# A change to a kernel

A Trainium2 kernel in raw Bass. Each change is traced through the code before it is run; then its result is given, and at the end why.

## The inputs

From the reference program:

~~~python
kernel_name = 'mk_xattn_seq_d1_seqx_r2_f32fa6'
~~~

The reference program's inputs, by name, type and shape:

~~~text
x: float32 [2, 2048, 640]
ctx_768: float32 [2, 128, 384]
L0_xattn_Wq: float32 [640, 640]
L0_xattn_Wk: float32 [384, 640]
L0_xattn_Wv: float32 [384, 640]
L0_xattn_Wq_ca: float32 [4, 640]
L0_xattn_Wk_ca: float32 [384, 640]
L0_xattn_Wv_ca: float32 [384, 640]
L0_xattn_Wout: float32 [640, 640]
L0_xattn_b_out: float32 [640]
~~~

## The kernel

This version passes the check below. Parts that the changes do not touch are left out, as marked.

~~~python
import numpy as np
import concourse.bass as bass
from concourse import mybir
from contextlib import ExitStack
F32, F32R = mybir.dt.float32, mybir.dt.float32r
ALU, ACT, AX = mybir.AluOpType, mybir.ActivationFunctionType, mybir.AxisListType
P = 128
B, S, H = 2, 2048, 640
NH, D = 8, 80
CAD = 384
NT = 4
NK = P - NT
SCALE = float(D) ** -0.5
TILES = S // P
KT = H // P
CT = CAD // P
SETS, R = 2, 4
BANK = 512
SLOTS = 32
HALF = H // 2
GROUPS = TILES // 2
G2 = 2 * P
YW = (NT - 1) * NH
YC = 2 * YW + 1
CW = 2 * NK + NH * NT
STRIDE = 1096
MMW = KT * STRIDE
QUADS = SETS * TILES
EW = R * CAD
E_BUFS, HI_BUFS, LO_BUFS = 3, 3, 2
X_BUFS = 3
UNITS = 2 * CT
# ... lines 33 to 39 stand in the diff
RIGHT = ({2: (4,), 3: (4, 5)}, {3: (6,), 4: (6, 7)})
def head_pieces():
    return [[(h, max(h * D, j * P) - j * P, min((h + 1) * D, (j + 1) * P) - j * P) for h in range(NH)
             if h * D < (j + 1) * P and (h + 1) * D > j * P] for j in range(KT)]
def head_strips(pieces):
    before = [max([h * D - j * P for j in range(KT) for p in pieces[j] if p[0] == h] + [0]) for h in range(NH)]
    after = [max(P - D - (h * D - j * P) for j in range(KT) for p in pieces[j] if p[0] == h) for h in range(NH)]
    at = [before[0]]
    for h in range(1, NH):
        at.append(at[-1] + D + max(after[h - 1], before[h]))
    return at, at[-1] + D + max(after[NH - 1], 0)
def gather_pairs():
    index = np.linspace(0, CAD - 1, S).astype(np.int64)
    assert (index == (np.arange(S) * (CAD - 1)) // (S - 1)).all()
# ... lines 54 to 59 left out
def mm_at(j, k):
    if k == 0:
        return j * STRIDE, CW
    width = [3 * NK + YW * (len(y_left(a, j)) + len(y_right(a, j))) for a in range(2)]
# ... lines 64 to 66 left out
def s_at(j, h):
    k = 1 + h // 3 if h < 6 else 0
    at = mm_at(j, k)[0] + (YW * len(y_left(k - 1, j)) if k else 0)
    return at + (h % 3 if k else h - 6) * NK
def part_order():
    last = [(TILES - 2, 0), (TILES - 2, 1), (TILES - 1, 0), (TILES - 2, 2), (TILES - 1, 1), (TILES - 1, 2)]
# ... lines 73 to 79 stand in the diff
    ctx = ExitStack()
    with ctx:
        def sb(name, shape, dt=F32):
            return ctx.enter_context(nc.sbuf_tensor(name, shape, dt))
        def sem(name):
            return ctx.enter_context(nc.semaphore(name))
# ... lines 86 to 89 left out
        with nc.sbuf_tensor("sel_f", [P, len(pairs), P], F32) as sel_f:
            pass
        sel = sb("sel", [P, len(pairs), P], F32R)
        with nc.sbuf_tensor("wv_in", [P, 2, CT, H], F32) as wv_in:
            pass
        wo_hi = sb("wo_hi", [P, KT, H], F32R)
        with nc.sbuf_tensor("wo_in", [P, KT, H], F32) as wo_in:
            pass
        wo_lo = sb("wo_lo", [P, KT, H], F32R)
        v_tok = sb("v_tok", [P, B, H])
        vs_hi = sb("vs_hi", [P, strip_w], F32R)
        vs_lo = sb("vs_lo", [P, strip_w], F32R)
        with nc.sbuf_tensor("e_hi", [P, HI_BUFS, EW], F32R) as e_hi, nc.sbuf_tensor("vcab", [3 * NH * NT, H], F32R) as vcab:
            pass
        mm_hi = sb("mm_hi", [P, MMW], F32R)
        with (nc.sbuf_tensor("e_lo", [P, LO_BUFS, EW], F32R) as e_lo, nc.sbuf_tensor("e2nd", [P, EW], F32) as e2nd,
              nc.sbuf_tensor("ns0", [P, 2, CAD], F32) as ns0):
            pass
        mm_lo = sb("mm_lo", [P, MMW], F32R)
        xin = sb("xin", [P, X_BUFS, H])
        ctxT = sb("ctxT", [P, CT, B, P])
        with nc.sbuf_tensor("kT", [P, NH, B * P], F32) as kT:
            pass
# ... lines 113 to 119 left out
        caT = sb("caT", [P, CT, B, NT])
# ... lines 121 to 133 left out
        with nc.sbuf_tensor("xTr", [P, H], F32) as xTr:
            pass
        e2 = sb("e2", [P, CT * NH, NT])
        p2 = sb("p2", [P, CT, NH * NT])
        p2s = sb("p2s", [P, CT, 3, NH * NT], F32R)
        p2c = sb("p2c", [NH * NT, BANK])
        with nc.sbuf_tensor("ctx_tok", [P, B, CAD], F32) as ctx_tok:
# ... lines 141 to 146 stand in the diff
              nc.sbuf_tensor("tmp_rest", [P, H - 2 * NH * YW + H], F32), nc.sbuf_tensor("bias", [P, H], F32) as bias):
            pass
        xT_hi = sb("xT_hi", [P, 2, KT, P], F32R)
        xT_lo = sb("xT_lo", [P, 2, KT, P], F32R)
        with nc.sbuf_tensor("wqT", [P, NH, H], F32) as wqT:
            with nc.sbuf_tensor("raw1", [P, KT * SETS, R, P], F32) as raw1:
                pass
            with (nc.sbuf_tensor("wk_in", [P, 2, CT, H], F32) as wk_in,
                  nc.sbuf_tensor("wq_in", [P, KT, H], F32) as wq_in, nc.sbuf_tensor("wqca_in", [NT, H], F32) as wqca_in,
                  nc.sbuf_tensor("v_ca", [B * NT, H], F32) as v_ca):
                pass
        with (nc.sbuf_tensor("pT_hi", [P, NH, G2], F32R) as pT_hi, nc.sbuf_tensor("pT_lo", [P, NH, G2], F32R) as pT_lo,
              nc.sbuf_tensor("oT_hi", [P, KT, G2], F32R) as oT_hi, nc.sbuf_tensor("oT_lo", [P, KT, G2], F32R) as oT_lo,
              nc.sbuf_tensor("res", [P, 2, H], F32) as res, nc.sbuf_tensor("exT", [P, NH, G2], F32) as exT):
            pass
        gT = sb("gT", [P, SETS, S], F32R)
        ybuf = sb("ybuf", [P, TILES, 3 * NH // 2, YC], F32R)
        aTs = sb("aTs", [P, SETS, R, CAD], F32R)
        PS = ctx.enter_context(nc.psum_tensor("PS", [P, 8, BANK], F32))
        def flat(first, banks=2):
            return PS[:, first:first + banks, :].rearrange("p b n -> p (b n)")
# ... lines 168 to 173 left out
        def s_ps(T, h):
            k = 1 + h // 3 if h < 6 else 0
            at = (2 * YW + h % 3 * NK) if k else (h - 6) * NK
            return PS[:, slot(T, k), at:at + NK]
        def g_ps(T):
            return PS[:, slot(T, 0), 2 * NK:CW].rearrange("p (h t) -> p h t", h=NH)
        def y_ps(T, k):
            at = slot(T, k) * BANK
            w = 2 * YW + 3 * NK
            return PS[:, :, :].rearrange("p b n -> p (b n)")[:, at:at + 2 * w].rearrange("p (a n) -> p a n", a=2)[:, :, 0:2 * YW]\
                .rearrange("p a (h d) -> p a h d", h=2)
        def y_to(i, k, lo):
            at = lo * (YW + 1)
            return ybuf[:, i].rearrange("p (a q t) d -> p q a t d", a=2, t=3)[:, k - 1, :, 1:3, at:at + YW]
        def y_of(i, h):
            m = h // 2
            rows = ybuf[:, i].rearrange("p k d -> p (k d)")
# ... lines 191 to 197 left out
        def mm_two(half, j, h):
            at, step = s_at(j, h), s_at(j, h + 1) - s_at(j, h)
            return half[:, at:at + 2 * step].rearrange("p (r k) -> p r k", r=2)[:, :, 0:NK]
        def mm_heads(half, j, k):
            at = s_at(j, (6, 0, 3)[k])
            n = 2 if k == 0 else 3
            return half[:, at:at + n * NK].rearrange("p (h k) -> p h k", h=n)
        def mm_g(half):
            return half[:, :].rearrange("p (j n) -> p j n", j=KT)[:, :, 2 * NK:CW]
        def y_runs(j):
            runs = []
            for k in range(2):
                at, w = mm_at(j, k + 1)
# ... lines 211 to 216 left out
        def strip(half, j, h):
            at = strip_at[h] - (h * D - j * P)
            return half[:, at:at + P]
# ... lines 220 to 235 left out
        raw_kept = nc.dram_tensor("raw_kept", (P, KT * NH, P), F32, kind="Internal").ap()
        ex_kept = nc.dram_tensor("ex_kept", (B, TILES, P, NH * P), F32, kind="Internal").ap()
        p2_kept = nc.dram_tensor("p2_kept", (B, NH * NT, S), F32, kind="Internal").ap()
        ident0, ident_made, mask_made, sel_made, vs_zero = sem("ident0"), sem("ident_made"), sem("mask_made"), sem("sel_made"), sem("vs_zero")
        dve_zero, ex_zero, aTs_zero = sem("dve_zero"), sem("ex_zero"), sem("aTs_zero")
        wqca_in_s, ctx_in_s, wk_in_s, wkca_in_s, wv_in_s, wout_in_s = (sem("wqca_loaded"), sem("ctx_loaded"), [sem("wk_loaded0"), sem("wk_loaded1"), sem("wk_loaded2")], sem("wkca_loaded"), sem("wv_loaded"),
                                                            sem("wout_loaded"))
        wq_in_s = [sem("wq_loaded0"), sem("wq_loaded1")]
        bias_in = sem("bias_loaded")
        wca_ps, wca_made, ctxT_ps, ctxT_made, caT_made = sem("wca_ps"), sem("wca_made"), sem("ctxT_ps"), sem("ctxT_made"), sem("caT_made")
        kT_ps, kT_made, wqT_ps, wqT_made = sem("kT_ps"), sem("kT_made"), sem("wqT_ps"), sem("wqT_made")
        raw_ps, raw1_made, mmh_made, mml_made, ca0_made = sem("raw_ps"), sem("raw1_made"), sem("mmh_made"), sem("mml_made"), sem("ca0_made")
        v_ps, v_made, vca_in = sem("v_ps"), sem("v_made"), sem("vca_in")
        vsh_made, vsl_made, woh_made, wo_made = sem("vsh_made"), sem("vsl_made"), sem("woh_made"), sem("wo_made")
        wd_made, wdh_made, wdl_made, mmgh_made, mmy_made = sem("wd_made"), sem("wdh_made"), sem("wdl_made"), sem("mmgh_made"), sem("mmy_made")
        x_in = [sem("x_in0"), sem("x_in1"), sem("x_in2")]
        xTr_made, xTh_made, xTl_made = sem("xTr_made"), sem("xTh_made"), sem("xTl_made")
        sc_ps, neg_made, exp_made, yh_made, yl_made = sem("sc_ps"), sem("neg_made"), sem("exp_made"), sem("yh_made"), sem("yl_made")
        gsh_made, gs_made, gT_ps, gT_made = sem("gsh_made"), sem("gs_made"), sem("gT_ps"), sem("gT_made")
        rinv_made, norm_made = sem("rinv_made"), sem("norm_made")
        ex_out, ex_in = [sem("ex_out0"), sem("ex_out1")], [sem("ex_in0"), sem("ex_in1")]
        ones_made, aTm_zero, aTm_ps, aTm_made, ash_made, as_made = (sem("ones_made"), sem("aTm_zero"), sem("aTm_ps"), sem("aTm_made"),
                                                                    sem("ash_made"), sem("as_made"))
        mx_ps, mx_made, m14_made, mraw_made, asm_made = sem("mx_ps"), sem("mx_made"), sem("m14_made"), sem("mraw_made"), sem("asm_made")
        rowmask_zero, rowmask_made = sem("rowmask_zero"), sem("rowmask_made")
        aT_ps, aTa_made, aTd_made = sem("aT_ps"), sem("aTa_made"), sem("aTd_made")
        sT_ps, e_made, eha_made, ehd_made, elo_made, pv_done = (sem("sT_ps"), sem("e_made"), sem("eha_made"), sem("ehd_made"),
                                                                sem("elo_made"), sem("pv_done"))
        acc_done, ehalf_made = sem("acc_done"), sem("ehalf_made")
        nsa_made, nsd_made, nT_ps, rl_made, tmp_made, s2_made = (sem("nsa_made"), sem("nsd_made"), sem("nT_ps"), sem("rl_made"),
                                                                 sem("tmp_made"), sem("s2_made"))
        m2_made, s2d_made, e2_made, l2_made, r2_made, p2_made = (sem("m2_made"), sem("s2d_made"), sem("e2_made"), sem("l2_made"),
                                                                 sem("r2_made"), sem("p2_made"))
# ... lines 269 to 276 stand in the diff
        stored = [sem("stored0"), sem("stored1")]
        block = ctx.enter_context(nc.Block())
        x_rows = x.rearrange("b s n -> (b s) n")
        out_rows = out.rearrange("b s n -> (b s) n")
        @block.sync
        def _(sp):
            def load_x(u):
# ... lines 284 to 287 left out
                blocks = x_rows[row:row + P, :].rearrange("(i t) (j q k) -> q t j i k", i=4, j=KT, q=4)
                for q in range(4):
                    to = x_slot(u)[q * 32:(q + 1) * 32, :].rearrange("t (j i k) -> t j i k", j=KT, i=4)
                    sp.dma_start(to, blocks[q]).then_inc(x_in[u % X_BUFS], 16)
# ... lines 292 to 306 left out
            for j in range(KT):
                sp.wait_ge(raw1_made, 4 * (j + 1))
                sp.dma_start(raw_kept[:, j * NH:(j + 1) * NH, :], raw1[:, 2 * j:2 * j + 2].rearrange("p n r k -> p (n r) k")).then_inc(raw_out, 16)
            sp.wait_ge(v_made, 3)
            sp.dma_start(wo_in[:, :, :], wout.rearrange("(j p) n -> p j n", p=P)).then_inc(wout_in_s, 16)
            for b in range(B):
                sp.dma_start(v_tok[NK:P, b, :], v_ca[b * NT:(b + 1) * NT, :]).then_inc(vca_in, 16)
            for b in range(B):
# ... lines 315 to 331 left out
                sp.wait_ge(vca_in, B * 16)
                sp.wait_ge(vcab_zero, b + 1)
                sp.wait_ge(vsl_made, (b + 1) * NH)
                for m, half in enumerate((vs_hi, vs_hi, vs_lo)):
                    for h in range(NH):
                        sp.dma_start(vcab[(m * NH + h) * NT:(m * NH + h + 1) * NT, h * D:(h + 1) * D].bitcast(F32),
                                     half[NK:P, strip_at[h]:strip_at[h] + D].bitcast(F32)).then_inc(vcab_loaded, 16)
                def load_blocks(i):
                    for q in range(4):
                        sp.dma_start(ex[q * 32:(q + 1) * 32, i % 2].rearrange("t h (i k) -> t h i k", i=4),
                                     ex_kept[b, i].rearrange("(i t) (h q k) -> q t h i k", i=4, h=NH, q=4)[q]).then_inc(ex_in[i % 2], 16)
                def image_rows(g):
                    n = next(n for n, (i0, i1) in enumerate(CHUNKS) if i0 <= 2 * g < i1)
                    sp.wait_ge(p2c_out, (b * len(CHUNKS) + n + 1) * 16)
                    sp.wait_ge(exT_made, b * (TILES - OWN) + 2 * g)
                    sp.dma_start(exT[NK:P, :, :], p2_kept[b, :, g * G2:(g + 1) * G2].rearrange("(h t) n -> t h n", t=NT)).then_inc(image_in, 16)
                def keep_image(n):
                    i0, i1 = CHUNKS[n]
                    sp.wait_ge(p2c_made, b * len(CHUNKS) + n + 1)
                    sp.dma_start(p2_kept[b, :, i0 * P:i1 * P], p2c[:, 0:(i1 - i0) * P]).then_inc(p2c_out, 16)
                def store(i):
# ... lines 353 to 355 left out
                    if i + X_BUFS < TILES or b + 1 < B:
                        load_x(x_use(b, 1, i) + X_BUFS)
                for i in range(OWN):
                    sp.wait_ge(pT_ps, OWN * b + i + 1)
                    load_blocks(OWN + i)
# ... lines 361 to 388 stand in the diff
            sp.wait_ge(last_out, B * 16)
            sp.wait_ge(p2c_out, B * len(CHUNKS) * 16)
        @block.gpsimd
        def _(pool):
            nc.gpsimd.memset(one[:, :], 1.0).then_inc(ident0, 1)
# ... lines 394 to 407 left out
            for n, (i, c) in enumerate(pairs):
                base = (CAD - 1) * P * i - (S - 1) * P * c
                nc.gpsimd.affine_select(out=sel_f[:, n, :], in_=sel_f[:, n, :], compare_op=ALU.is_ge, fill=0.0, base=base,
                                        pattern=[[CAD - 1, P]], channel_multiplier=-(S - 1)).then_inc(sel_made, 1)
            pool.wait_ge(sel_made, 1 + len(pairs))
            for n, (i, c) in enumerate(pairs):
                base = (CAD - 1) * P * i - (S - 1) * P * c
                nc.gpsimd.affine_select(out=sel_f[:, n, :], in_=sel_f[:, n, :], compare_op=ALU.is_gt, fill=0.0,
                                        base=(S - 1) - base, pattern=[[-(CAD - 1), P]],
# ... lines 417 to 422 left out
            def g_columns(b):
# ... lines 424 to 426 left out
                nc.gpsimd.tensor_tensor(mm_g(mm_lo), wca[:, :, :, :].rearrange("p j h t -> p j (h t)"), mm_g(mm_hi).bitcast(F32),
# ... lines 428 to 453 left out
            def normalise(b, i):
                T = b * TILES + i
                pool.wait_ge(rinv_made, T + 1)
                nc.gpsimd.tensor_tensor(ex[:, i % 2, :, 0:NK], ex[:, i % 2, :, 0:NK],
                                        rinv[:, i % 2, :].unsqueeze(2).broadcast_to([P, NH, NK]), ALU.mult).then_inc(norm_made, 1)
# ... lines 459 to 464 left out
            nc.gpsimd.memset(ex[:, :, :, NK:P], 0.0).then_inc(ex_zero, 1)
            pool.wait_ge(raw1_made, 4 * KT)
            nc.gpsimd.tensor_tensor(ca1[:, :, :], raw1[:, :, :, NK:P].rearrange("p n r t -> p (n r) t"), ones([P, KT * SETS * R, NT], 1),
                                    ALU.mult).then_inc(ca1_made, 1)
            pool.wait_ge(ca1_made, 1)
            pool.wait_ge(raw_out, KT * 16)
            pool.wait_ge(vca_in, B * 16)
            z_rows = ybuf[:, :, :, :].rearrange("p i (m t) d -> p i m t d", t=3)
            nc.gpsimd.memset(z_rows[:, :, :, 0, :].bitcast(F32), 0.0).then_inc(z_made, 1)
            nc.gpsimd.memset(aTs[:, 0].bitcast(F32), 0.0).then_inc(aTs_zero, 1)
            for b in range(B):
                normalise(b, 0)
                if b:
                    pool.wait_ge(oT_ps, b * GROUPS * KT)
                    for u in range(2):
                        pool.wait_ge(stored[u], b * GROUPS * 16)
                    nc.gpsimd.memset(z_rows[:, 0:KEEP, :, 0, :].bitcast(F32), 0.0).then_inc(z_made, 1)
# ... lines 482 to 484 left out
                if b == 0:
                    pool.wait_ge(sel_made, 1 + 2 * len(pairs))
                    nc.gpsimd.tensor_tensor(sel[:, :, :], sel_f[:, :, :], ones([P, len(pairs), P], 1), ALU.mult).then_inc(sel_r, 1)
# ... lines 488 to 498 left out
                nc.gpsimd.memset(vcab[:, :].bitcast(F32), 0.0).then_inc(vcab_zero, 1)
# ... lines 500 to 505 left out
                nc.gpsimd.tensor_tensor(last_ex().rearrange("p (h k) -> p h k", h=NH)[:, :, 0:NK], last_ex().rearrange("p (h k) -> p h k", h=NH)[:, :, 0:NK],
                                        rinv[:, (TILES - 1) % 2, :].unsqueeze(2).broadcast_to([P, NH, NK]), ALU.mult).then_inc(norm_made, 1)
                pool.wait_ge(bias_in, (b + 1) * 16)
                pool.wait_ge(oT_ps, (b * GROUPS + 1) * KT)
                for i in range(TILES):
                    add_bias(i)
                    if b == 0 and i == 3:
                        g_columns(1)
                        y_columns(1)
        @block.scalar
        def _(act):
            def first_keys(b):
                act.wait_ge(aTm_ps, b + 1)
                act.wait_ge(aTm_zero, b + 1)
                for r in range(R):
                    nc.scalar.activation(aTm[r * SLOTS:r * SLOTS + 16, r, :], PS[r * SLOTS:r * SLOTS + 16, 7 if b else 2, 0:CAD],
                                         ACT.Copy).then_inc(aTm_made, 1)
            first_keys(0)
            for h in range(NH):
                act.wait_ge(wqT_ps, h + 1)
                nc.scalar.activation(wqT[0:D, h, :], flat(2 * (h % 2))[0:D, 0:H], ACT.Copy).then_inc(wqT_made, 1)
            for m in range(4 * KT):
                j, h = m // 4, 2 * (m % 4)
                act.wait_ge(raw_ps, m + 1)
                ps = PS[:, m % 8, :].rearrange("p (r b k) -> p r b k", r=2, b=B)
                nc.scalar.activation(mm_two(mm_hi, j, h), ps[:, :, 0, 0:NK], ACT.Copy).then_inc(mmh_made, 1)
                nc.scalar.activation(raw1[:, m // 2, 2 * (m % 2):2 * (m % 2) + 2, :], ps[:, :, 1, :], ACT.Copy).then_inc(raw1_made, 1)
            for b in range(B):
                def xT(i):
# ... lines 535 to 538 left out
                    nc.scalar.activation(xT_hi[:, i % 2].rearrange("p k n -> p (k n)"), xTr[:, :], ACT.Copy).then_inc(xTh_made, 1)
                def exps(i, k):
                    T = b * TILES + i
                    act.wait_ge(neg_made, part(T, k) + 1)
                    if k:
                        if T == 0:
                            act.wait_ge(raw_out, KT * 16)
                            act.wait_ge(ca1_made, 1)
                        nc.scalar.activation(y_to(i, k, 0), y_ps(T, k), ACT.Copy).then_inc(yh_made, 1)
                    else:
                        act.wait_ge(gs_made, T + 1)
                        if i >= 2:
                            act.wait_ge(ex_out[i % 2], (b * GROUPS + i // 2) * 16)
# ... lines 552 to 565 left out
                def g(i):
                    T = b * TILES + i
                    act.wait_ge(gT_ps, T + 1)
                    nc.scalar.activation(gT[:, :, i * P:(i + 1) * P], PS[:, 5, P:P + SETS * P].rearrange("p (s n) -> p s n", s=SETS),
                                         ACT.Copy).then_inc(gT_made, 1)
# ... lines 571 to 576 left out
                if b:
                    for u in range(2):
                        act.wait_ge(stored[u], b * GROUPS * 16)
# ... lines 580 to 603 left out
                def take(s):
                    act.wait_ge(acc_done, b * SETS + s + 1)
                    nc.scalar.activation(ns_of(s)[0:2 * YC, 0, :], PS[0:2 * YC, 6, 0:CAD], ACT.Copy).then_inc(nsa_made, 1)
                for p in range(QUADS):
                    quad_exps(p)
                def pT(i):
                    T = b * TILES + i
                    if i < OWN:
                        act.wait_ge(pT_ps, OWN * b + i + 1)
# ... lines 613 to 626 stand in the diff
                    nc.scalar.activation(p2c[:, 0:(i1 - i0) * P], PS[0:NH * NT, bank, at:at + (i1 - i0) * P], ACT.Copy).then_inc(p2c_made, 1)
                pT(0)
                pT(1)
                take(1)
                def oT(g):
                    if g:
                        act.wait_ge(out_ps, b * TILES + 2 * g)
# ... lines 634 to 641 stand in the diff
                    nc.scalar.activation(e2[:, g0:g1, :], e2[:, g0:g1, :], ACT.Exp, scale=-1.0).then_inc(e2_made, 1)
                def next_high(n):
                    j, k = n // 3, n % 3
# ... lines 645 to 666 stand in the diff
            def first_keys(b):
                def as_half(c, lo):
                    return as_[:, c, :, 0:16].rearrange("p h (a l t) -> p h a l t", a=2, l=2)[:, :, :, lo, :]
                def ca(c):
                    return caT[:, c, b, :].unsqueeze(1).unsqueeze(1).broadcast_to([P, NH, 2, NT])
# ... lines 672 to 684 left out
            for c in range(CT):
                dve.wait_ge(ctxT_ps, c + 1)
                nc.vector.tensor_copy(ctxT[:, c].rearrange("p b n -> p (b n)"), PS[:, 4 + c, 0:B * P]).then_inc(ctxT_made, 1)
            dve.wait_ge(ctxT_made, CT)
            nc.vector.tensor_copy(caT[:, :, :, :], ctxT[:, :, :, NK:P]).then_inc(caT_made, 1)
# ... lines 690 to 703 left out
            for m in range(4 * KT):
# ... lines 705 to 709 left out
                nc.vector.tensor_copy(ca0[:, 2 * m:2 * m + 2, :], ps[:, :, 0, NK:P]).then_inc(ca0_made, 1)
            for b in range(B):
# ... lines 712 to 723 left out
                def least(i, k):
                    T = b * TILES + i
                    dve.wait_ge(sc_ps, part(T, k) + 1)
                    h0, h1 = ((6, 8), (0, 3), (3, 6))[k]
                    at = 2 * YW if k else 0
# ... lines 729 to 757 left out
                if b == 0:
# ... lines 759 to 764 left out
                    dve.wait_ge(v_ps, B + 1)
# ... lines 766 to 774 left out
                if b == 0:
                    dve.wait_ge(z_made, 1)
                else:
                    for u in range(2):
                        dve.wait_ge(stored[u], b * GROUPS * 16)
# ... lines 780 to 829 left out
                for r in (0, 1):
                    nc.vector.tensor_copy(aTs[r * SLOTS:r * SLOTS + 18, 0, r, :], PS[r * SLOTS:r * SLOTS + 18, 6, 0:CAD]).then_inc(aTd_made, 1)
                dve.wait_ge(aT_ps, 2 * b + 2)
                dve.wait_ge(rowmask_made, R)
                nc.vector.tensor_tensor(aTs[:, 1], PS[:, 7, 0:CAD].unsqueeze(1).broadcast_to([P, R, CAD]),
                                        rowmask[:, :].unsqueeze(2).broadcast_to([P, R, CAD]), ALU.mult).then_inc(aTd_made, 1)
                y_low(TILES - 1, 2)
                inv(TILES - 1)
                def take(s):
                    dve.wait_ge(pv_done, b * QUADS + (s + 1) * TILES)
                    nc.vector.tensor_copy(ns_of(s)[0:2 * YC, 1, :], PS[0:2 * YC, 7, 0:CAD]).then_inc(nsd_made, 1)
                for p in range(QUADS):
# ... lines 842 to 853 left out
                    for c0, c1 in zip(cols, cols[1:]):
                        nc.vector.tensor_tensor(e_lo[:, p % LO_BUFS, c0:c1], e_of(p)[:, c0:c1], e_hi[:, p % HI_BUFS, c0:c1].bitcast(F32), ALU.subtract)\
                            .then_inc(elo_made if c1 == EW else ehalf_made, 1)
# ... lines 857 to 877 left out
                def probs2(n):
# ... lines 879 to 889 left out
                    for m in (0, 2):
                        nc.vector.tensor_copy(p2s[:, c0:c1, m, :], p2[:, c0:c1, :]).then_inc(p2h_made, 1)
                    dve.wait_ge(p2h_made, 2 * (2 * b + n + 1))
                    nc.vector.tensor_tensor(p2s[:, c0:c1, 1, :], p2[:, c0:c1, :], p2s[:, c0:c1, 0, :].bitcast(F32), ALU.subtract).then_inc(p2l_made, 1)
                def blocks_T(i):
                    loads = b * (TILES // 2 - 1) * 64 + (b + 1) * 16 + i // 2 * 64
                    dve.wait_ge(ex_in[i % 2], loads)
                    nc.vector.transpose(exT[:, :, i % 2 * P:(i % 2 + 1) * P], ex[:, i % 2]).then_inc(exT_made, 1)
                def pT(i):
                    T = b * TILES + i
                    dve.wait_ge(pTh_made, T + 1)
                    n, ps = (NK, pT_ps_of(i)[0:NK].rearrange("p (h n) -> p h n", h=NH)) if i < OWN else (P, exT[:, :, i % 2 * P:(i % 2 + 1) * P])
                    nc.vector.tensor_tensor(pT_lo[0:n, :, i % 2 * P:(i % 2 + 1) * P], ps,
# ... lines 903 to 908 stand in the diff
                def add_x(i):
                    T, u = b * TILES + i, i % 2
                    x = x_slot(x_use(b, 1, i))
                    dve.wait_ge(out_ps, T + 1)
                    dve.wait_ge(xbias, T + 1)
                    if T >= 2:
                        dve.wait_ge(stored[u], (b * GROUPS + i // 2) * 16)
                    nc.vector.tensor_tensor(res[:, u, :].rearrange("p (f n) -> p f n", f=2), PS[:, out_bank(i):out_bank(i) + 2, 0:HALF],
                                            x.rearrange("p (f n) -> p f n", f=2), ALU.add).then_inc(res_made, 1)
                def next_low(n):
                    j, k = n // 3, n % 3
                    dve.wait_ge(mmh_made, 4 * KT + n + 1)
                    nc.vector.tensor_tensor(mm_heads(mm_lo, j, k), mm_heads(mm_lo, j, k).bitcast(F32), mm_heads(mm_hi, j, k).bitcast(F32), ALU.subtract)\
# ... lines 922 to 933 left out
                blocks_T(2)
                blocks_T(3)
                for g_ in range(GROUPS):
                    oT(g_)
                    if g_ + 1 < GROUPS:
                        pT(2 * g_ + 2)
                        pT(2 * g_ + 3)
                    if g_ == 0:
# ... lines 942 to 953 stand in the diff
                            first_keys(b + 1)
                        if g_ + 1 == GROUPS:
# ... lines 956 to 962 stand in the diff
                    if g_:
                        add_x(2 * g_ + 1)
        @block.tensor
        def _(pe):
            mul = nc.tensor.matmul
            pe.wait_ge(ident_made, 1)
            pe.wait_ge(ctx_in_s, 16)
            for c in range(CT):
                for b in range(B):
                    last = nc.tensor.transpose(PS[:, 4 + c, b * P:(b + 1) * P], ctx_tok[:, b, c * P:(c + 1) * P], ident[:, :])
                last.then_inc(ctxT_ps, 1)
            def kT_part(h, w, t0, t1):
                ps = PS[0:D, 4 + h // 2, h % 2 * B * P:(h % 2 + 1) * B * P].rearrange("p (b n) -> p b n", b=B)
                for c in range(CT):
                    last = mul(ps[:, :, t0:t1], wk_in[:, w, c, h * D:(h + 1) * D], ctxT[:, c, :, t0:t1], skip_group_check=True,
# ... lines 978 to 984 left out
            for c in range(CT):
                pe.wait_ge(wk_in_s[c], 16)
                for h in range(NH):
                    if c == 0 and h % 2 == 0 and h < 6:
                        pe.wait_ge(ctxT_made, h // 2 + 1)
                    ps = PS[0:D, 4 + h // 2, h % 2 * B * P:(h % 2 + 1) * B * P].rearrange("p (b n) -> p b n", b=B)
                    mul(ps[:, :, 0:NK], wk_in[:, 0, c, h * D:(h + 1) * D], ctxT[:, c, :, 0:NK], skip_group_check=True,
# ... lines 992 to 1028 left out
            for b in range(B):
# ... lines 1030 to 1038 left out
                def unit(i, n):
# ... lines 1040 to 1042 left out
                    if n == 0 and i == 0:
                        pe.wait_ge(aTm_made, (b + 1) * R)
                        if b == 0:
                            pe.wait_ge(v_made, B + 1)
# ... lines 1047 to 1056 left out
                def scores(i, k, at, units_at, stacks):
                    T = b * TILES + i
                    t = part(T, k)
                    if t >= 4:
# ... lines 1061 to 1063 left out
                        else:
                            pe.wait_ge(yl_made, 2 * (b0 * TILES + i0) + k0)
# ... lines 1066 to 1121 left out
                def sT(p):
# ... lines 1123 to 1133 left out
                    for r in range(R):
# ... lines 1135 to 1140 left out
                        at = r * CAD
                        while at < (r + 1) * CAD:
                            to = min((r + 1) * CAD, (at // BANK + 1) * BANK)
                            last = mul(flat(sT_bank(p), 3)[:, at:to], gT[:, s, kt * P:(kt + 1) * P], aTs[:, s, r, at - r * CAD:to - r * CAD],
                                       start=True, stop=True, skip_group_check=True)
                            at = to
                    last.then_inc(sT_ps, 1)
                def pv(p):
                    N = b * QUADS + p
                    s, kt = p // TILES, p % TILES
                    if p == 0:
                        pe.wait_ge(z_made, b + 1)
# ... lines 1153 to 1159 left out
                    for r in range(R):
# ... lines 1161 to 1164 left out
                        mul(PS[0:y_cols(r), 6 + r // 2, 0:CAD], y_of(kt, s * R + r), e_hi[:, p % HI_BUFS, r * CAD:(r + 1) * CAD],
                            start=(kt == 0 and r % 2 == 0), stop=False, skip_group_check=True)
# ... lines 1167 to 1170 left out
                    for r in range(R):
                        if p + 1 == QUADS and r == R // 2:
                            pe.wait_ge(elo_made, N + 1)
                        last = mul(PS[0:y_cols(r), 6 + r // 2, 0:CAD], y_of(kt, s * R + r), e_lo[:, p % LO_BUFS, r * CAD:(r + 1) * CAD],
                                   start=False, stop=(kt == TILES - 1 and r % 2 == 1), skip_group_check=True)
                        if kt == TILES - 1 and r == 1:
                            last.then_inc(acc_done, 1)
                    last.then_inc(pv_done, 1)
                def nT(c):
                    for n in range(2 * SETS):
                        last = nc.tensor.transpose(PS[:, 5 + c, n * 2 * YC:(n + 1) * 2 * YC], ns_of(n // 2)[0:2 * YC, n % 2, c * P:(c + 1) * P],
# ... lines 1182 to 1197 stand in the diff
                    if i == 0:
                        pe.wait_ge(e_made, (b + 1) * QUADS - 1)
                    else:
                        pe.wait_ge(eha_made, (b + 1) * QUADS // 2)
                    for h in range(NH):
                        last = nc.tensor.transpose(pT_ps_of(i)[0:NK, h * P:(h + 1) * P], ex[:, i % 2, h, 0:NK], ident[:, :])
# ... lines 1204 to 1212 left out
                def own_heads():
                    passes = ((vs_hi, pT_hi), (vs_lo, pT_hi), (vs_hi, pT_lo))
                    for n, (vv, pp) in enumerate(passes):
                        if n == 0:
                            pe.wait_ge(vsl_made, (b + 1) * NH)
                            pe.wait_ge(pTh_made, b * TILES + 2)
                            pe.wait_ge(pTl_made, b * TILES + 1)
                        if n == 2:
                            pe.wait_ge(pTl_made, b * TILES + 2)
                        for j in range(KT):
                            if n == 0 and j == 3:
                                pe.wait_ge(nsa_made, SETS * (b + 1))
                                pe.wait_ge(nsd_made, SETS * (b + 1))
                                nT(0)
                            for k, (h, c0, c1) in enumerate(pieces[j]):
                                mul(PS[:, oT_bank(0, j), 0:G2], strip(vv, j, h)[0:NK], pp[0:NK, h, :], start=(n == 0 and k == 0), stop=False,
# ... lines 1229 to 1239 stand in the diff
                def heads_T(g):
                    pe.wait_ge(pTl_made, b * TILES + 2 * g + 2)
                    for j in range(KT):
# ... lines 1243 to 1256 stand in the diff
                        pe.wait_ge(res_made, T if g == 1 and u == 0 else T - 1)
# ... lines 1258 to 1263 stand in the diff
                                last = mul(PS[:, out_bank(2 * g + u) + f, 0:HALF], l[:, j, u * P:(u + 1) * P], rr[:, j, f * HALF:(f + 1) * HALF],
                                           start=(j == 0 and n == 0), stop=(j == KT - 1 and n == 2))
                    last.then_inc(out_ps, 1)
# ... lines 1267 to 1279 stand in the diff
                    output(g, 1)
_INS = ['x', 'ctx_768', 'L0_xattn_Wq', 'L0_xattn_Wk', 'L0_xattn_Wv', 'L0_xattn_Wq_ca', 'L0_xattn_Wk_ca', 'L0_xattn_Wv_ca',
        'L0_xattn_Wout', 'L0_xattn_b_out']
def kernel(**inputs):
    import concourse.bacc as bacc
# ... lines 1285 to 1291 left out
    args.append(nc.dram_tensor("out_0", (B, S, H), F32, kind="ExternalOutput").ap())
# ... lines 1293 to 1295 left out
~~~

## The check

Each version is built for the chip and then run in the instruction-level simulator with its race detector on. The run must end, and the outputs must be finite and agree with the reference within bounds. A version can fail by a data race, a semaphore race, a deadlock, NaN or inf, wrong values, a read of memory that it has not written, or a refusal by the build. The simulator fills memory that was never written with NaN and refuses most reads of bytes that still belong to an earlier tile.

## Change 1, to the kernel above

~~~diff
--- before.py
+++ after.py
@@ -33,7 +33,8 @@
 UNITS_B = TILES * UNITS
 V_BANK = (6, 2, 6)
 OWN = 2
-CHUNKS = ((2, 4), (4, 8), (8, 12), (12, 16))
+STACKED = 4
+CHUNKS = ((4, 8), (8, 12), (12, 16))
 KEEP = 11
 HERE = 3
 LEFT = ({0: (0, 1), 1: (1,)}, {1: (2, 3), 2: (3,)})
@@ -73,7 +74,7 @@
     return [(i, k) for i in range(TILES - 2) for k in range(3)] + last
 def build(nc, x, ctx_in, wq, wk, wv, wqca, wkca, wvca, wout, bout, out):
     pairs = gather_pairs()
-    assert pairs[:CHUNKS[0][1]] == [(i, 0) for i in range(CHUNKS[0][1])]
+    assert pairs[:STACKED] == [(i, 0) for i in range(STACKED)]
     chunk_pairs = [[n for n, (i, c) in enumerate(pairs) if i0 <= i < i1] for i0, i1 in CHUNKS]
     pieces = head_pieces()
     strip_at, strip_w = head_strips(pieces)
@@ -141,6 +142,9 @@
             pass
         with (nc.sbuf_tensor("ns1", [P, 2, CAD], F32) as ns1, nc.sbuf_tensor("p2T", [3 * NH * NT, G2], F32R) as p2T,
               nc.sbuf_tensor("e01", [P, 2, EW], F32) as e01):
+            pass
+        with (nc.sbuf_tensor("ns1_room", [P, 2, CAD], F32), nc.sbuf_tensor("p2T_room", [3 * NH * NT, G2], F32R),
+              nc.sbuf_tensor("e0_room", [P, EW], F32), nc.sbuf_tensor("p2T2", [3 * NH * NT, G2], F32R) as p2T2):
             pass
         aTm = sb("aTm", [P, R, CAD], F32R)
         with (nc.sbuf_tensor("xT_used", [P, H], F32), nc.sbuf_tensor("tmp", [P, YW, NH, 2], F32) as tmp,
@@ -269,8 +273,9 @@
         p2h_made, p2l_made, sel_r = sem("p2h_made"), sem("p2l_made"), sem("sel_r")
         p2c_ps, p2c_made, p2c_out, image_in, exT_made = sem("p2c_ps"), sem("p2c_made"), sem("p2c_out"), sem("image_in"), sem("exT_made")
         last_in, last_out = sem("last_in"), sem("last_out")
-        raw_out, raw_in, ca1_made, z_made = sem("raw_out"), sem("raw_in"), sem("ca1_made"), sem("z_made")
-        vcab_zero, vcab_loaded, p2T_made = sem("vcab_zero"), sem("vcab_loaded"), sem("p2T_made")
+        raw_out, raw_in, ca1_made, z_made = sem("raw_out"), [sem("raw_in0"), sem("raw_in1"), sem("raw_in2")], sem("ca1_made"), sem("z_made")
+        vcab_zero, vcab_loaded, p2T_made, p2T_ps = (sem("vcab_zero"), sem("vcab_loaded"), sem("p2T_made"),
+                                                            sem("p2T_ps"))
         pT_ps, pTh_made, pTl_made = sem("pT_ps"), sem("pTh_made"), sem("pTl_made")
         oT_ps, oTh_made, oTl_made = sem("oT_ps"), sem("oTh_made"), sem("oTl_made")
         out_ps, xbias, res_made = sem("out_ps"), sem("xbias"), sem("res_made")
@@ -361,28 +366,32 @@
                 sp.wait_ge(elo_made, (b + 1) * QUADS)
                 sp.dma_start(last_ex(), ex_kept[b, TILES - 1]).then_inc(last_in, 16)
                 sp.dma_start(bias[:, :], bout.partition_broadcast(P)).then_inc(bias_in, 16)
-                keep_image(0)
+                for i in range(STACKED, STACKED + 2):
+                    sp.wait_ge(exT_made, b * (TILES - OWN) + i - STACKED + 1)
+                    load_blocks(i)
                 sp.wait_ge(norm_made, (b + 1) * TILES)
                 sp.dma_start(ex_kept[b, TILES - 1], last_ex()).then_inc(last_out, 16)
-                image_rows(1)
                 for g in range(GROUPS):
-                    if g + 2 < GROUPS:
-                        if 2 * g + 6 == TILES:
-                            sp.wait_ge(last_out, (b + 1) * 16)
-                        load_blocks(2 * g + 4)
-                        load_blocks(2 * g + 5)
                     store(2 * g)
+                    if g == 0:
+                        keep_image(0)
+                        image_rows(2)
                     store(2 * g + 1)
-                    if g + 1 < GROUPS - 1:
-                        if g < len(CHUNKS) - 1:
-                            keep_image(g + 1)
+                    if 1 <= g < GROUPS - 2:
+                        if g < len(CHUNKS):
+                            keep_image(g)
                         image_rows(g + 2)
-                    if g == 1 and b + 1 < B:
+                    if 2 * g + 6 == TILES - 2:
+                        sp.wait_ge(last_out, (b + 1) * 16)
+                    if g < GROUPS - 3:
+                        for i in range(2 * g + 6, 2 * g + 8):
+                            load_blocks(i)
+                    if 1 <= g < 4 and b + 1 < B:
                         sp.wait_ge(raw_out, KT * 16)
                         sp.wait_ge(nT_ps, CT * (b + 1))
-                        for j in range(KT):
+                        for j in ((0, 1), (2, 3), (4,))[g - 1]:
                             for k, (h0, h1) in enumerate(((6, 8), (0, 3), (3, 6))):
-                                sp.dma_start(mm_heads(mm_lo, j, k).bitcast(F32), raw_kept[:, j * NH + h0:j * NH + h1, 0:NK]).then_inc(raw_in, 16)
+                                sp.dma_start(mm_heads(mm_lo, j, k).bitcast(F32), raw_kept[:, j * NH + h0:j * NH + h1, 0:NK]).then_inc(raw_in[g - 1], 16)
             for u in range(2):
                 sp.wait_ge(stored[u], B * TILES // 2 * 16)
                 sp.wait_ge(ex_out[u], B * TILES // 2 * 16)
@@ -613,14 +622,18 @@
                         nc.scalar.activation(pT_hi[0:NK, :, i % 2 * P:(i % 2 + 1) * P], pT_ps_of(i)[0:NK].rearrange("p (h n) -> p h n", h=NH),
                                              ACT.Copy).then_inc(pTh_made, 1)
                     else:
-                        act.wait_ge(image_in, (b * (GROUPS - 1) + i // 2) * 16)
+                        if i < STACKED:
+                            act.wait_ge(exT_made, b * (TILES - OWN) + i - OWN + 1)
+                        else:
+                            act.wait_ge(image_in, (b * (GROUPS - 2) + i // 2 - 1) * 16)
                         act.wait_ge(oT_ps, (b * GROUPS + i // 2) * KT)
                         nc.scalar.activation(pT_hi[:, :, i % 2 * P:(i % 2 + 1) * P], exT[:, :, i % 2 * P:(i % 2 + 1) * P], ACT.Copy).then_inc(pTh_made, 1)
                 def take_p2T():
-                    act.wait_ge(p2c_ps, b * len(CHUNKS) + 1)
-                    nc.scalar.activation(p2T[:, :], PS[0:3 * NH * NT, 5, 0:G2], ACT.Copy).then_inc(p2T_made, 1)
+                    act.wait_ge(p2T_ps, b + 1)
+                    for to, at in ((p2T, 0), (p2T2, G2)):
+                        nc.scalar.activation(to[:, :], PS[0:3 * NH * NT, 5, at:at + G2], ACT.Copy).then_inc(p2T_made, 1)
                 def take_p2c(n):
-                    (i0, i1), (bank, at) = CHUNKS[n], ((5, G2), (4, 0), (5, 0), (4, 0))[n]
+                    (i0, i1), (bank, at) = CHUNKS[n], ((4, 0), (5, 0), (4, 0))[n]
                     act.wait_ge(p2c_ps, b * len(CHUNKS) + n + 1)
                     if b or n:
                         act.wait_ge(p2c_out, (b * len(CHUNKS) + n) * 16)
@@ -634,8 +647,6 @@
                     for j in range(KT):
                         act.wait_ge(oT_ps, (b * GROUPS + g) * KT + j + 1)
                         nc.scalar.activation(oT_hi[:, j, :], PS[:, oT_bank(g, j), 0:G2], ACT.Copy).then_inc(oTh_made, 1)
-                        if g == 1 and j == 2:
-                            take_p2c(1)
                 def soft2(n):
                     act.wait_ge(s2d_made, 2 * b + n + 1)
                     g0, g1 = ((0, NH), (NH, CT * NH))[n]
@@ -645,22 +656,21 @@
                     nc.scalar.activation(mm_heads(mm_hi, j, k), mm_heads(mm_lo, j, k).bitcast(F32), ACT.Copy).then_inc(mmh_made, 1)
                 soft2(0)
                 take_p2T()
-                take_p2c(0)
                 for g in range(GROUPS):
                     oT(g)
                     if g == 1:
+                        take_p2c(1)
+                    if g == 2:
                         take_p2c(2)
-                    if g == 2:
-                        take_p2c(3)
                     if g + 1 < GROUPS:
                         pT(2 * g + 2)
                         pT(2 * g + 3)
                     if g == 0:
                         soft2(1)
+                        take_p2c(0)
                     if b + 1 < B:
-                        if g == 2:
-                            act.wait_ge(raw_in, 3 * KT * 16)
-                        for n in range(3 * g - 6, 3 * g - 3) if 2 <= g < 7 else ():
+                        for n in range(4 * g - 12, min(4 * g - 8, 3 * KT)) if 3 <= g < 7 else ():
+                            act.wait_ge(raw_in[n // 6], (6, 6, 3)[n // 6] * 16)
                             next_high(n)
         @block.vector
         def _(dve):
@@ -903,6 +913,8 @@
                                             pT_hi[0:n, :, i % 2 * P:(i % 2 + 1) * P].bitcast(F32), ALU.subtract).then_inc(pTl_made, 1)
                 def oT(g):
                     for j in range(KT):
+                        if g == 1 and j == 2:
+                            add_x(1)
                         dve.wait_ge(oTh_made, (b * GROUPS + g) * KT + j + 1)
                         nc.vector.tensor_tensor(oT_lo[:, j, :], PS[:, oT_bank(g, j), 0:G2], oT_hi[:, j, :].bitcast(F32), ALU.subtract)\
                             .then_inc(oTl_made, 1)
@@ -942,12 +954,15 @@
                         heads_sum(1)
                         heads_sum(2)
                         soft2(1)
-                    add_x(2 * g_)
-                    if g_ == 0:
+                        dve.wait_ge(pTl_made, b * TILES + STACKED)
+                        blocks_T(4)
                         probs2(1)
-                        add_x(1)
+                        add_x(0)
+                        blocks_T(5)
+                    else:
+                        add_x(2 * g_)
                     if b + 1 < B:
-                        for n in range(3 * g_ - 6, 3 * g_ - 3) if 2 <= g_ < 7 else ():
+                        for n in range(4 * g_ - 12, min(4 * g_ - 8, 3 * KT)) if 3 <= g_ < 7 else ():
                             next_low(n)
                         if g_ + 4 == GROUPS:
                             dve.wait_ge(last_out, (b + 1) * 16)
@@ -956,7 +971,7 @@
                             dve.wait_ge(p2c_out, (b + 1) * len(CHUNKS) * 16)
                             x_blocks(b + 1, 0)
                             next_xT()
-                    if g_ + 2 < GROUPS:
+                    if 1 <= g_ < GROUPS - 2:
                         dve.wait_ge(pTl_made, b * TILES + 2 * g_ + 4)
                         blocks_T(2 * g_ + 4)
                         blocks_T(2 * g_ + 5)
@@ -1182,16 +1197,18 @@
                                                    ident[0:2 * YC, 0:2 * YC])
                     last.then_inc(nT_ps, 1)
                 def gather(n):
-                    (i0, i1), (bank, first) = CHUNKS[n], ((5, G2), (4, 0), (5, 0), (4, 0))[n]
-                    if n >= 2:
-                        pe.wait_ge(p2c_made, b * len(CHUNKS) + n - 1)
+                    (i0, i1), (bank, first) = CHUNKS[n], ((4, 0), (5, 0), (4, 0))[n]
+                    if n == 1:
+                        pe.wait_ge(p2T_made, 2 * (b + 1))
+                    if n == 2:
+                        pe.wait_ge(p2c_made, b * len(CHUNKS) + 1)
                     blocks = sorted({pairs[m][1] for m in chunk_pairs[n]})
                     for c in blocks:
                         ms = [m for m in chunk_pairs[n] if pairs[m][1] == c]
                         at, w = first + (pairs[ms[0]][0] - i0) * P, len(ms) * P
                         for lo in range(2):
                             last = mul(PS[0:NH * NT, bank, at:at + w], p2s[:, c, lo, :], sel[:, ms[0]:ms[-1] + 1, :].rearrange("p m n -> p (m n)"),
-                                       skip_group_check=True, start=(n > 0 and c == blocks[0] and lo == 0), stop=(c == blocks[-1] and lo == 1))
+                                       skip_group_check=True, start=(c == blocks[0] and lo == 0), stop=(c == blocks[-1] and lo == 1))
                     last.then_inc(p2c_ps, 1)
                 def pT(i):
                     pe.wait_ge(ex_in[i], (b * (TILES // 2 - 1) * 4 + b + 1) * 16)
@@ -1229,11 +1246,10 @@
                                     skip_group_check=True)
                     pe.wait_ge(sel_r, 1)
                     pe.wait_ge(p2l_made, 2 * b + 1)
-                    mul(PS[0:3 * NH * NT, 5, 0:G2], p2s[:, 0].rearrange("p m n -> p (m n)"), sel[:, 0:OWN, :].rearrange("p i n -> p (i n)"),
-                        start=True, stop=True, skip_group_check=True)
-                    gather(0)
+                    mul(PS[0:3 * NH * NT, 5, :], p2s[:, 0].rearrange("p m n -> p (m n)"), sel[:, 0:STACKED, :].rearrange("p i n -> p (i n)"),
+                        start=True, stop=True, skip_group_check=True).then_inc(p2T_ps, 1)
                     pe.wait_ge(vcab_loaded, (b + 1) * 3 * NH * 16)
-                    pe.wait_ge(p2T_made, b + 1)
+                    pe.wait_ge(p2T_made, 2 * b + 1)
                     for j in range(KT):
                         mul(PS[:, oT_bank(0, j), 0:G2], vcab[:, j * P:(j + 1) * P], p2T[:, :], start=False, stop=True,
                             skip_group_check=True).then_inc(oT_ps, 1)
@@ -1243,14 +1259,15 @@
                         pe.wait_ge(oTl_made, (b * GROUPS + g) * KT + j - 1)
                         if g == 1 and j < 2:
                             pe.wait_ge(tmp_made, CT * b + 2 + j)
+                        rows = NK if g == 1 else P
                         for n, (vv, pp) in enumerate(((vs_hi, pT_hi), (vs_lo, pT_hi), (vs_hi, pT_lo))):
                             for k, (h, c0, c1) in enumerate(pieces[j]):
-                                last = mul(PS[:, 6 + j % 2, 0:G2], strip(vv, j, h), pp[:, h, :],
-                                           start=(n == 0 and k == 0), stop=(n == 2 and k + 1 == len(pieces[j])))
+                                last = mul(PS[:, 6 + j % 2, 0:G2], strip(vv, j, h)[0:rows], pp[0:rows, h, :],
+                                           start=(n == 0 and k == 0), stop=(g > 1 and n == 2 and k + 1 == len(pieces[j])))
+                        if g == 1:
+                            pe.wait_ge(p2T_made, 2 * (b + 1))
+                            last = mul(PS[:, 6 + j % 2, 0:G2], vcab[:, j * P:(j + 1) * P], p2T2[:, :], start=False, stop=True)
                         last.then_inc(oT_ps, 1)
-                        if g == 1 and j == 2:
-                            pe.wait_ge(p2l_made, 2 * b + 2)
-                            gather(1)
                 def output(g, u):
                     T = b * TILES + 2 * g + u
                     if g:
@@ -1258,6 +1275,10 @@
                     else:
                         pe.wait_ge(oTl_made, (b * GROUPS) * KT + (1, KT)[u])
                     for j in range(KT):
+                        if g == 0 and u == 0 and j == 3:
+                            pe.wait_ge(oTl_made, (b * GROUPS + 1) * KT)
+                            nT(1)
+                            nT(2)
                         pe.wait_ge(oTl_made, (b * GROUPS + g) * KT + j + 1)
                         for n, (l, rr) in enumerate(((oT_hi, wo_hi), (oT_hi, wo_lo), (oT_lo, wo_hi))):
                             for f in range(2):
@@ -1267,13 +1288,13 @@
                 own_heads()
                 pe.wait_ge(wo_made, KT)
                 output(0, 0)
-                nT(1)
-                nT(2)
                 output(0, 1)
+                pe.wait_ge(p2l_made, 2 * b + 2)
+                gather(0)
                 for g in range(1, GROUPS):
                     heads_T(g)
                     if g < 3:
-                        gather(g + 1)
+                        gather(g)
                     output(g, 0)
                     if g + 1 == GROUPS and b + 1 < B:
                         first_keys(b + 1)
~~~

### Trace

1. Hunks in order.
   - Constants: `STACKED = 4`; CHUNKS drops (2,4), so 3 chunks. The pairs assert now uses 4.
   - SBUF: `p2T2` is added behind three "room" tensors.
   - Semaphores: `raw_in` becomes three, and `p2T_ps` is new.
   - SP: blocks 4 and 5 load early, keep_image, image_rows and load_blocks move, and raw loads split over g = 1..3.
   - ACT: pT for i = 2 and 3 waits `exT_made`; `take_p2T` takes two halves of bank 5; take_p2c and next_high move.
   - DVE: add_x(1) moves into oT(1), blocks_T(4) and blocks_T(5) move earlier within g_=0, and next_low goes to 4 per group.
   - PE: one 512-column matmul goes to bank 5, heads_T(1) adds `vcab` × `p2T2`, nT(1) and nT(2) move inside output(0,0), and the gathers move.

2. Does p2T2 sit on live bytes? In floats per partition from the start of `ns1`: ns1_room 0..768, p2T_room 768..1024, e0_room 1024..2560, p2T2 2560..2816. The permanent `aTm` takes 0..1536. After it come xT_used 1536..2176, tmp 2176..2560, tmp_rest 2560..3456 and bias 3456..4096. So p2T2 lies in unnamed tmp_rest, clear of tmp and bias. It overlays e01[:,1,0:256] and the tail of xT_hi[:,1]. The e01 reads precede `elo_made` on DVE, then p2l_made, then PE, then ACT. The next batch writes xT_hi[:,1] after PE has passed heads_T(1). This placement holds.

3. ex slots on SP. load_blocks(4) waits `exT_made` >= 14b+1, load_blocks(5) >= 14b+2, so blocks_T(2) and blocks_T(3) have read their slots. At g=0, `image_rows(2)` waits 14b+4 (blocks_T(5) done), and then 6 and 7 load. At g=1, image_rows(3) waits 14b+6, then 8 and 9 load. At g=4, image_rows(6) waits 12, last_out is waited, then 14 and 15 load. At g=5, image_rows(7) waits 14. For i=4, b=0, blocks_T wants 16+128 = 144, and the issued total on ex_in[0] is 16+64+64 = 144. The counts agree.

4. image_in: image_rows runs for g=2..7, 6 per batch. ACT wants (6b + i//2 - 1)*16, so i=4 wants 16 and i=14 wants 96. exT rows NK:P for blocks 2 and 3 are written by the transpose, and heads_T(1) uses only 0:NK. This is consistent.

5. Is there a deadlock at g=0? DVE: oT(0), pT(2), pT(3), heads_sum(1), heads_sum(2) (needing nT(1) and nT(2)). PE issues those at j==3 of output(0,0) after `oTl_made` >= (8b+1)*5, which DVE oT(0) supplies earlier. Then come soft2(1), blocks_T(4), probs2(1), add_x(0) (out_ps from output(0,0)) and blocks_T(5). PE after output(0,1) waits p2l_made 2b+2, which probs2(1) gives. add_x(1) in oT(1) at j=2 needs output(0,1), already issued. output(1,0) needs res_made 16b+2, given there. SP store(1) follows image_rows(2), which needs only blocks_T(5) and p2c. No cycle appears.

6. raw_in: 6, 6 and 3 loads of 16. next_high n = 0..3 at g=3, 4..7, 8..11, then 12..14 at g=6. `n // 6` picks the semaphore: n=6 wants raw_in[1] at 96 and n=12 raw_in[2] at 48. Each threshold is the full count, so no early meeting is possible.

7. Banks. The 512-column stack fits bank 5 exactly, with M=96. ACT takes both halves, and gather(1) into bank 5 waits `p2T_made` >= 2(b+1). gather(0) goes to bank 4 right after output(0,1), where the old write to bank 4 came in heads_T(1) behind oTl of g=1. The lines for oT_bank and out_bank are left out, so whether out_bank(0) can include bank 4 is not decided.

8. `vcab` is now read later: `vcab[:, j * P:(j + 1) * P], p2T2` in heads_T(1), where the last read used to be in own_heads. What else owns vcab's bytes? `e_hi` (3*1536 = 4608 floats) and `vcab` (640) are opened together and closed, and then `mm_hi = sb(...)` takes the same start with MMW = 5*1096 = 5480. So vcab is mm_hi floats 4608..5248, in the j=4 stretch 4384..5480.

9. Who writes mm_hi while b=0 still runs? next_high is one writer: first at g=3, behind ACT's oT(3), so after heads_T(1). g_columns forms mm_lo as wca minus `mm_g(mm_hi).bitcast(F32)`, and e_hi and vcab have overwritten batch 0's columns, so mm_g(mm_hi) must be refilled for batch 1. In stretch j=4, mm_g covers 4384+248 to 4384+280, that is 4632..4664, which is vcab columns 24..56. The j=0 matmul of heads_T(1) reads columns 0..128.

10. What orders Pool behind those reads? Pool waits `oT_ps` >= (b*GROUPS + 1)*KT = 5, which used to mark the last vcab read. The new reads end only at oT_ps 6..10. add_bias(3) needs x use 3, loaded by `load_x(x_use(b, 1, i) + X_BUFS)` in store(0). That follows add_x(0), which waits only output(0,0). Neither reaches heads_T(1), which PE issues after output(0,1) and gather(0). The raw-load guard, `nT_ps` at CT*(b+1), would not help either: nT(2) is now inside output(0,0).

11. Could a hidden wait close it? Lines 424-426 and the body of y_columns are left out; the diff does not change them. On the printed lines, Pool's write to mm_hi and PE's read of vcab are unordered. The Trainium skill's overview page says engines run in parallel, ordered only by semaphores, and unsynchronised access to the same memory is a hazard.

12. Does vcab survive otherwise? Its next zeroing and loading are in b=1, long after. The p2T2 operand is F32R [96,256] against vcab [96,128], output [128,256] in bank 6 or 7: legal. The accumulation opens with start=True at n=0, k=0 on the same bank and continues with start=False.

13. Weighing: slot counts, images, raw chunks and p2T2's placement all close. The open fault is the longer life of vcab inside mm_hi against Pool's batch-1 columns, whose printed guard still counts only group 0. Bank 4 is a lesser doubt. The forecast is a data race between PE's vcab reads in heads_T(1) and Pool's writes of mm_hi for batch 1, unless an unprinted wait orders them.

Verdict before the run: it fails with a data race (chance of passing: 35 in 100).

### Result

The version failed with a data race.

~~~text
RaceCondition: Single-core race (core 0)
WRITE(mm_hi) without proper synchronization with prior op READ(vcab) which is PE instruction #1699, but this WRITE is only synchronized with PE instructions through #1658.
Prior Instruction I-6544 :  PE Matmult wait:S[p2T_made]>=2 out=[dt.float32@PS_set+3072:[[4096, 128], [1, 256]]] in=[dt.float32r@p2T2_set:[[256, 96], [1, 256]], dt.float32r@vcab_set:[[640, 96], [1, 128]]] start_tensor_calc=False stop_tensor_calc=True tile_size=(128, 128) tile_position=(0, 0)  update:S[oT_ps]++1
Current Instruction I-843 :  PL TensorTensor out=[dt.float32r@mm_hi_set+248:[[5480, 128], [1096, 5], [1, 32]]] in=[dt.float32@wca_set:[[160, 128], [1, 160]], dt.float32@one_set:[[1, 128], [0, 5], [0, 32]]] op=AluOpType.mult  update:S[mmgh_made]++1
~~~

## Trying a fix

Steps 8 to 10 found it: I-843 is `g_columns(1)` writing mm_hi+248, I-6544 the `p2T2` matmul reading `vcab`; PE #1699 lies beyond Pool's #1658. Pool needs `oT_ps` at 10, placed after `add_bias(3)`: raising the earlier wait would starve `add_x(0)`, which precedes `oT(1)`.

~~~diff
--- before.py
+++ after.py
@@ -520,4 +520,5 @@
                     add_bias(i)
                     if b == 0 and i == 3:
+                        pool.wait_ge(oT_ps, (b * GROUPS + 2) * KT)
                         g_columns(1)
                         y_columns(1)
~~~

At 10, `oT_ps` counts all five `vcab` matmuls of `heads_T(1)`, so both column writers follow them. The biases for rows 0 to 3 are already given, so `add_x(0)` and `add_x(1)` can feed `oTl_made` and no cycle appears. PE alone raises the count in order, so no semaphore race is expected. The remaining risk is a hidden second fault, chiefly around bank 4, whose `out_bank` line is left out. Chance of passing: 80 in 100.

The patched version passed the check.

The run confirms that a wait for 10 at this place closes the race without a deadlock or a further reported fault; the patched version was not run on a chip. It cures the fault and keeps the whole change. It orders both column writers, and `add_bias(4)` onward, behind `heads_T(1)` in batch 0. The printed write touches only columns 24 to 56 of `vcab`, which the `j` = 0 matmul reads, so for that write alone a wait for 6 would follow the read (not run). Whether `y_columns(1)` touches `vcab` at all is not printed. `add_x` does not itself raise `oTl_made`: `add_x(0)` stands on DVE in front of `oT(1)`, and `add_x(1)` inside it, in front of its third raise. That raising the earlier wait would starve `add_x(0)` was not run, and it rests on the left-out body of `add_bias`, taken to raise `xbias`.

## Why change 1 failed

Bytes that two names share are free for the second only after the last read of the first. Before the change that read was in `own_heads`, the fifth raise of `oT_ps`, so the wait before the `add_bias` loop covered it. The overview page of the Trainium skill says that engines are ordered only by semaphores, so on a chip too Pool may overwrite `vcab` before PE reads it (not run).

The trace in hindsight. Steps 8 to 10 decided it, and they hold: the overlay, the shared columns, and a wait of 5 against reads ending at 10. The message confirms the overlap and the missing order; the columns and counts follow from the code. Step 9 inferred the write in `g_columns` from "must be refilled", its line being left out; the message prints that write. In step 10 the words "waits only" hold for the wait on PE's work; `add_x(0)` also waits on `xbias`. Step 11 could not exclude an unprinted wait; the message does. Step 7 left bank 4 open over `out_bank`; the patched version keeps that code, so under the simulator the doubt closes, as do the slot and deadlock questions of steps 3 to 6. Step 5 assumed the needs of `heads_sum`, whose lines are left out.

To carry over. When a change adds a later reader of a buffer whose bytes another name reuses, list every writer of those bytes and recount the wait that orders each one against the last read of the bytes it writes, including waits the diff leaves untouched.
